# Split bias and low-rank constant rows staged through DRAM and loaded into the stacks during phase 1; adapter product padded to a full 128×128 matmul

A Trainium2 kernel in raw Bass, reviewed for correctness before it was run.

## The reference

~~~python
import numpy as np
import jax
import jax.numpy as jnp
def _softmax(x, axis=-1):
    return jax.nn.softmax(x, axis=axis)
def _gelu(x):
    return jax.nn.gelu(x, approximate=True)
def _silu(x):
    return jax.nn.silu(x)
def _sigmoid(x):
    return jax.nn.sigmoid(x)
def _layernorm(x, axis=-1, eps=1e-05):
    m = jnp.mean(x, axis=axis, keepdims=True)
    v = jnp.var(x, axis=axis, keepdims=True)
    return (x - m) / jnp.sqrt(v + eps)
def _scatter_add(tgt, idx, src, axis=0):
    return tgt.at[idx].add(src)
def _segment_sum(src, seg, n):
    return jax.ops.segment_sum(src, seg, n)
kernel_name = 'mk_cond_resid_d4_seqx_r4_e90b1c'
def setup_inputs(seed: int=0):
    np.random.seed(seed)
    _w = jnp.asarray
    def _rec_inputs():
        import jax
        import jax.numpy as jnp
        _rk = jax.random.key(seed)
        x = -0.0003929 + 0.9999 * jax.random.normal(jax.random.fold_in(_rk, 1), (128, 64, 1024), jnp.float32)
        _lenS = 64 - jax.random.randint(jax.random.fold_in(_rk, 7), (128,), 0, max(1, 64 // 4) + 1, jnp.int32)
        _lenS2 = 64 - jax.random.randint(jax.random.fold_in(_rk, 8), (128,), 0, max(1, 64 // 4) + 1, jnp.int32)
        itok_B_8_3872 = jax.random.randint(jax.random.fold_in(_rk, 11), (128,), 8, 3873, jnp.int32)
        itok_B_0_15 = jax.random.randint(jax.random.fold_in(_rk, 12), (128,), 0, 16, jnp.int32)
        itok_B_6_15 = jax.random.randint(jax.random.fold_in(_rk, 13), (128,), 6, 16, jnp.int32)
        itok_B_0_2 = jax.random.randint(jax.random.fold_in(_rk, 14), (128,), 0, 3, jnp.int32)
        return (x, itok_B_8_3872, itok_B_0_15, itok_B_6_15, itok_B_0_2)
    x, itok_B_8_3872, itok_B_0_15, itok_B_6_15, itok_B_0_2 = _rec_inputs()
    def _L0_cond_setup():
        import math
        import jax, jax.numpy as jnp
        import numpy as np
        H, N, B, L = (64, 64, 16, 1024)
        DT_MIN, DT_MAX = (0.001, 0.1)
        def _get_kernel(log_dt, C, log_A_real, A_imag, length):
            Cc = C[..., 0] + 1j * C[..., 1]
            dt = jnp.exp(log_dt)
            A = -jnp.exp(log_A_real) + 1j * A_imag
            dtA = A * dt[:, None]
            P = dtA[:, :, None] * jnp.arange(length, dtype=jnp.float32)
            Cs = Cc * (jnp.exp(dtA) - 1.0) / A
            K = 2.0 * jnp.einsum('hn,hnl->hl', Cs, jnp.exp(P)).real
            return K
        key = jax.random.key(seed)
        ks = jax.random.split(key, 6)
        u = jax.random.normal(ks[0], (B, H, L), dtype=jnp.float32)
        length = jax.random.randint(ks[1], (B,), 0, L)
        log_dt = jax.random.uniform(ks[2], (H,), dtype=jnp.float32) * (math.log(DT_MAX) - math.log(DT_MIN)) + math.log(DT_MIN)
        C = jax.random.normal(ks[3], (H, N, 2), dtype=jnp.float32)
        log_A_real = jnp.log(0.5 * jnp.ones((H, N), dtype=jnp.float32))
        A_imag = math.pi * jnp.broadcast_to(jnp.arange(N, dtype=jnp.float32), (H, N))
        D = jax.random.normal(ks[4], (H,), dtype=jnp.float32)
        return {'u': u, 'length': length, 'log_dt': log_dt, 'C': C, 'log_A_real': log_A_real, 'A_imag': A_imag, 'D': D}
    _L0_cond_all = _L0_cond_setup()
    _L0_cond_in = {k: v for k, v in _L0_cond_all.items() if k in ('log_dt', 'C', 'log_A_real', 'A_imag', 'D')}
    del _L0_cond_all
    def _L1_cond_setup():
        import jax, jax.numpy as jnp
        import numpy as np
        B, C, T = (64, 64, 1024)
        S, D = (16, 64)
        key = jax.random.key(seed)
        k1, k2, k3 = jax.random.split(key, 3)
        x = jax.random.normal(k1, (B, C, T), dtype=jnp.float32)
        condition = jax.random.randint(k2, (B,), 0, S, dtype=jnp.int64)
        bound = float(np.sqrt(6.0 / C))
        weights = jax.random.uniform(k3, (S, C, D), dtype=jnp.float32, minval=-bound, maxval=bound)
        return {'x': x, 'condition': condition, 'weights': weights}
    _L1_cond_all = _L1_cond_setup()
    _L1_cond_in = {k: v for k, v in _L1_cond_all.items() if k in ('weights',)}
    del _L1_cond_all
    def _L2_cond_setup():
        import jax, jax.numpy as jnp
        import numpy as np
        B, S, D_IN, D_OUT = (4, 512, 1024, 1024)
        RANK, MAX_LORAS = (16, 32)
        key = jax.random.key(seed)
        ks = jax.random.split(key, 6)
        x = jax.random.normal(ks[0], (B, S, D_IN), dtype=jnp.float32)
        adapter_ids = jax.random.randint(ks[1], (B,), 0, MAX_LORAS)
        base_weight = jax.random.normal(ks[2], (D_OUT, D_IN), dtype=jnp.float32) * D_IN ** (-0.5)
        base_bias = jax.random.normal(ks[3], (D_OUT,), dtype=jnp.float32) * 0.01
        lora_A_w = jax.random.normal(ks[4], (MAX_LORAS, RANK, D_IN), dtype=jnp.float32) * D_IN ** (-0.5)
        lora_B_w = jax.random.normal(ks[5], (MAX_LORAS, D_OUT, RANK), dtype=jnp.float32) * RANK ** (-0.5)
        return {'x': x, 'adapter_ids': adapter_ids, 'base_weight': base_weight, 'base_bias': base_bias, 'lora_A_w': lora_A_w, 'lora_B_w': lora_B_w}
    _L2_cond_all = _L2_cond_setup()
    _L2_cond_in = {k: v for k, v in _L2_cond_all.items() if k in ('base_weight', 'base_bias', 'lora_A_w', 'lora_B_w')}
    del _L2_cond_all
    def _L3_cond_setup():
        import jax, jax.numpy as jnp
        import numpy as np
        B, S, D_IN, D_OUT = (4, 512, 1024, 1024)
        R, NUM_LABELERS = (32, 5)
        LORA_SCALING = 16 / 32
        key = jax.random.key(seed)
        k1, k2, k3, k4, k5 = jax.random.split(key, 5)
        x = jax.random.normal(k1, (B, S, D_IN), dtype=jnp.float32)
        labeler_index = jax.random.randint(k2, (B,), 0, NUM_LABELERS, dtype=jnp.int64)
        W = jax.random.normal(k3, (D_OUT, D_IN), dtype=jnp.float32) * 0.02
        lora_A = jax.random.normal(k4, (NUM_LABELERS, D_IN, R), dtype=jnp.float32) * 0.02
        lora_B_w = jax.random.normal(k5, (D_OUT, R), dtype=jnp.float32) * 0.02
        return {'x': x, 'labeler_index': labeler_index, 'W': W, 'lora_A': lora_A, 'lora_B_w': lora_B_w}
    _L3_cond_all = _L3_cond_setup()
    _L3_cond_in = {k: v for k, v in _L3_cond_all.items() if k in ('W', 'lora_A', 'lora_B_w')}
    del _L3_cond_all
    return {'x': x, 'itok_B_8_3872': itok_B_8_3872, 'itok_B_0_15': itok_B_0_15, 'itok_B_6_15': itok_B_6_15, 'itok_B_0_2': itok_B_0_2, 'L0_cond_log_dt': _L0_cond_in['log_dt'], 'L0_cond_C': _L0_cond_in['C'], 'L0_cond_log_A_real': _L0_cond_in['log_A_real'], 'L0_cond_A_imag': _L0_cond_in['A_imag'], 'L0_cond_D': _L0_cond_in['D'], 'L1_cond_weights': _L1_cond_in['weights'], 'L2_cond_base_weight': _L2_cond_in['base_weight'], 'L2_cond_base_bias': _L2_cond_in['base_bias'], 'L2_cond_lora_A_w': _L2_cond_in['lora_A_w'], 'L2_cond_lora_B_w': _L2_cond_in['lora_B_w'], 'L3_cond_W': _L3_cond_in['W'], 'L3_cond_lora_A': _L3_cond_in['lora_A'], 'L3_cond_lora_B_w': _L3_cond_in['lora_B_w']}
def reference(x, itok_B_8_3872, itok_B_0_15, itok_B_6_15, itok_B_0_2, L0_cond_log_dt, L0_cond_C, L0_cond_log_A_real, L0_cond_A_imag, L0_cond_D, L1_cond_weights, L2_cond_base_weight, L2_cond_base_bias, L2_cond_lora_A_w, L2_cond_lora_B_w, L3_cond_W, L3_cond_lora_A, L3_cond_lora_B_w):
    import jax
    import jax.numpy as jnp
    def _L0_cond_ref(u, length, log_dt, C, log_A_real, A_imag, D):
        import math
        import jax, jax.numpy as jnp
        import numpy as np
        H, N, B, L = (64, 64, 16, 1024)
        DT_MIN, DT_MAX = (0.001, 0.1)
        def _get_kernel(log_dt, C, log_A_real, A_imag, length):
            Cc = C[..., 0] + 1j * C[..., 1]
            dt = jnp.exp(log_dt)
            A = -jnp.exp(log_A_real) + 1j * A_imag
            dtA = A * dt[:, None]
            P = dtA[:, :, None] * jnp.arange(length, dtype=jnp.float32)
            Cs = Cc * (jnp.exp(dtA) - 1.0) / A
            K = 2.0 * jnp.einsum('hn,hnl->hl', Cs, jnp.exp(P)).real
            return K
        Bq, Hq, Lq = u.shape
        mask = (jnp.arange(Lq) < length[:, None]).astype(u.dtype)
        u_m = u * mask[:, None, :]
        kernel = _get_kernel(log_dt, C, log_A_real, A_imag, Lq)
        n = 2 * Lq
        k_f = jnp.fft.rfft(kernel, n=n)
        u_f = jnp.fft.rfft(u_m, n=n)
        y = jnp.fft.irfft(u_f * k_f, n=n)[..., :Lq]
        y = y + u_m * D[:, None]
        return y * mask[:, None, :]
    def _L1_cond_ref(x, condition, weights):
        import jax, jax.numpy as jnp
        import numpy as np
        B, C, T = (64, 64, 1024)
        S, D = (16, 64)
        W = weights[condition]
        return jnp.einsum('bct,bcd->bdt', x, W)
    def _L2_cond_ref(x, adapter_ids, base_weight, base_bias, lora_A_w, lora_B_w):
        import jax, jax.numpy as jnp
        import numpy as np
        B, S, D_IN, D_OUT = (4, 512, 1024, 1024)
        RANK, MAX_LORAS = (16, 32)
        result = jnp.einsum('bsd,od->bso', x, base_weight) + base_bias
        A = lora_A_w[adapter_ids]
        Bw = lora_B_w[adapter_ids]
        h = jnp.einsum('bsd,brd->bsr', x, A)
        lora_out = jnp.einsum('bsr,bor->bso', h, Bw)
        result = result + lora_out
        return result.astype(x.dtype)
    def _L3_cond_ref(x, labeler_index, W, lora_A, lora_B_w):
        import jax, jax.numpy as jnp
        import numpy as np
        B, S, D_IN, D_OUT = (4, 512, 1024, 1024)
        R, NUM_LABELERS = (32, 5)
        LORA_SCALING = 16 / 32
        base = jnp.einsum('bsi,oi->bso', x, W)
        labelers_A = lora_A[labeler_index]
        low = jnp.einsum('bsi,bir->bsr', x, labelers_A)
        delta = jnp.einsum('bsr,or->bso', low, lora_B_w) * LORA_SCALING
        return base + delta
    x = x + _L0_cond_ref(x, itok_B_8_3872, L0_cond_log_dt, L0_cond_C, L0_cond_log_A_real, L0_cond_A_imag, L0_cond_D)
    x = x + _L1_cond_ref(x, itok_B_0_15, L1_cond_weights)
    x = x + _L2_cond_ref(x, itok_B_6_15, L2_cond_base_weight, L2_cond_base_bias, L2_cond_lora_A_w, L2_cond_lora_B_w)
    x = x + _L3_cond_ref(x, itok_B_0_2, L3_cond_W, L3_cond_lora_A, L3_cond_lora_B_w)
    return x
_drawn_inputs = setup_inputs
def setup_inputs(seed=0):
    import zlib
    import numpy as np
    out = dict(_drawn_inputs(seed))
    spreads = {'L0_cond_log_A_real': (-0.6931471824645996, 0.2)}
    factors = {'L2_cond_base_bias': 38.274}
    for name, (base, spread) in spreads.items():
        noise = np.random.default_rng([zlib.crc32(name.encode()), seed]).standard_normal(out[name].shape)
        drawn = base * np.exp(spread * noise) if base else spread * noise
        out[name] = jnp.asarray(drawn.astype(out[name].dtype))
    for name, factor in factors.items():
        out[name] = (out[name] * factor).astype(out[name].dtype)
    return out
~~~

## The kernel before

This version passed the check below.

Parts that the change does not touch are left out, as marked.

~~~python
import math
import concourse.bass as bass
from concourse import mybir
F32, F32R = mybir.dt.float32, mybir.dt.float32r
I32, U8 = mybir.dt.int32, mybir.dt.uint8
ALU = mybir.AluOpType
ACT = mybir.ActivationFunctionType
B, C, T = 128, 64, 1024
N = 64
P = 128
K8 = T // P
S1 = 16
A2N, R2 = 32, 16
L3N, R3 = 5, 32
AR, LR = A2N * R2, L3N * R3
G = 32
HB = T // 2
TILES = B // 2
KR = 2 * R2 + 2 * R3
KS = 2 * R2 + R3
KC = 2 * R2 + 2
ROUND = 1.5 * 2.0 ** 23
TWO_PI = 6.283184
LOG2E = 1.4426950408889634
LN2_HI, LN2_LO = 0.693145751953125, 1.4286068203094172e-06
WT = T + KR
GW = 3 * P
GROUPS_OF = ((0, GW), (GW, 2 * GW), (2 * GW, WT))
TAIL = T - 2 * GW
QT = T // 4
TOEP = 3 * QT
TFOLD = 3 * QT - P
RAW0 = TOEP + TFOLD - T
LAYOUT_END = 229368
def program(nc, x, steps, cond, adapter, labeler, log_dt, ssm_c, log_a_real, a_imag, ssm_d,
            mix_w, w2, bias2, lora2_a, lora2_b, w3, lora3_a, lora3_b, out):
    base = (nc.sbuf_base + 63) // 64 * 64
    def at(name, shape, dtype, offset):
        size = math.prod(shape[1:]) * mybir.dt.size(dtype)
        assert base + offset + size <= LAYOUT_END, (name, base + offset + size)
# ... lines 41 to 70 left out
    a3raw, o = at("a3raw", [P, K8, LR], F32, o)
    b3_raw, o_part = at("b3_raw", [P, K8, R3], F32, o)
    part, o_grid = at("part", [P, 4, C], F32, o_part)
    grid, o = at("grid", [P, 2, G], F32, o_grid)
    phase, o = at("phase", [P, 6], F32, o)
    last, o = at("last", [G, 1], F32, o)
    dcol, o = at("dcol", [G, C], F32, o)
    bias_col, o = at("bias_col", [P, K8], F32, o)
    bias_p3, o = at("bias_p3", [P, K8], F32, o)
    lora_a_raw, o = at("lora_a_raw", [P, AR // P, T], F32, o_phase)
    b2_out, o = at("b2_out", [P, 2, T], F32R, o)
    c_out = []
    for i in range(AR // P + 1):
        t, o = at(f"c_out{i}", [P, LR], F32, o)
        c_out.append(t)
    hmask, o = at("hmask", [P, 2 * R2], F32, o)
    hm, o = at("hm", [KS, P], F32, o)
    hc, hs, hrow = [], [], []
    for name, two, shape, dtype in (("hrow", hrow, [P, P], F32), ("hc", hc, [KC, P], F32), ("hs", hs, [2 * KS, 2, P], F32R)):
        for i in range(2):
            t, o = at(f"{name}{i}", shape, dtype, o)
            two.append(t)
    assert o <= o_p3
    stack, o_stacks = [], o_phase
    for i in range(2):
        t, o_stacks = at(f"stack{i}", [2 * KS, 2, T], F32R, o_stacks)
        stack.append(t)
    bias_parts, _ = at("bias_parts", [1, 2, T], F32R, o_stacks)
    o = o_dense1
    def nat(name, cols, dtype=F32, parts=C):
        nonlocal o
        t, o = at(name, [parts, cols], dtype, o)
        return t
    logs, exps = nat("logs", N + 1), nat("exps", N + 1)
    e_k, e_f, e_q, e_2k = (nat(f"e_{n}", N + 1) for n in "kfqs")
    e_i = nat("e_i", N + 1, I32)
    aim, cri = nat("aim", N), nat("cri", 2 * N)
    decay, angle, em1, turns, frac, sin1, sinh, cosm1, zr, zi, den, nr, ni, tmp, tmp2 = (
        nat(f"n_{n}", N) for n in range(15))
    par = nat("par", 4 * 2 * N)
# ... lines 111 to 119 left out
    o = o_p3
    for name, to, count, shape, dtype in (
            ("ut", ut, 2, [P, 2, K8, P], F32R),
            ("dt", dt, 2, [P, 2, 2, P], F32R),
# ... lines 124 to 127 left out
        for i in range(count):
            t, o = at(f"{name}_{i}", shape, dtype, o)
            to.append(t)
    udiff, o = at("udiff", [P, 2, P], F32, o)
    shared_in, o = at("shared_in", [P, QT], F32, o)
    assert o <= o_st + 4 * T
    o = o_p3
    def pair(name, shape, dtype=F32):
        nonlocal o
        two = []
        for i in range(2):
            t, o = at(f"{name}{i}", shape, dtype, o)
            two.append(t)
        return two
    x1_in = pair("x1_in", [P, T])
    x2f = pair("x2f", [P, K8, P])
    x2t = pair("x2t", [P, 2, K8, P], F32R)
    y_out = pair("y_out", [P, T])
    a_gath = pair("a_gath", [P, K8, KR])
    m_gath = pair("m_gath", [P, P])
    c_gath = pair("c_gath", [KC, KR])
    ps = [nc.alloc_psum_tensor(f"ps{i}", [P, T], F32) for i in range(4)]
    kern_d = nc.dram_tensor("kern_d", [C, T + P], F32).ap()
    x1_d = nc.dram_tensor("x1_d", [B, C, T], F32).ap()
    b2_d = nc.dram_tensor("b2_d", [A2N, R2, 2, T], F32).ap()
    c_d = nc.dram_tensor("c_d", [AR + 1, LR], F32).ap()
    def f(ap):
        return ap.bitcast(F32)
    J_W3 = 0
    J_PAR = J_W3 + K8 + 1
    J_D0 = (J_PAR - 1, J_PAR + 1, J_PAR + 2, J_PAR + 3)
    J_A3 = J_D0[-1] + 1
    J_K = J_A3 + K8
    J_D1 = J_K + 2
    J_C = J_D1 + half_t
    J_ROW = J_C + AR // P + 1
    J_B3 = J_ROW + 1
    J_B2 = J_B3 + 1
    JOBS = J_B2 + AR // P
    LA_PS = (2, 3, 1)
    LA_ACT, LA_VECTOR = (4, 5), (0, 1, 2, 3, 6, 7)
    def bank(j):
        return 1 + j % 3 if j < J_D0[0] else j % 4
    def freed(j):
        return j + 1 if j < J_PAR else j
    SMALL, LATER = 3, 7
    CONSTS = 7 + 12 + 1
    FIXED = 3 + 2 * 4 + 5
    sem = nc.alloc_semaphore
    in_small, in_later, in_bias, in_la, in_b2, in_a3, in_b3, in_mix = (
        sem(f"in_{n}") for n in ("small", "later", "bias", "la", "b2", "a3", "b3", "mix"))
    in_w3 = [sem(f"in_w3_{i}") for i in range(K8)]
    in_w2 = [sem(f"in_w2_{i}") for i in range(K8)]
    consts = sem("consts")
    chain = sem("chain")
    pchain = sem("pchain")
    base_ready = sem("base_ready")
    trig_in, trig_out = sem("trig_in"), sem("trig_out")
    part_ready = sem("part_ready")
    fac_sum, fac_mid = sem("fac_sum"), sem("fac_mid")
    la_done, la_vector, la_scalar = sem("la_done"), sem("la_vector"), sem("la_scalar")
    fac_turns, fac_decay = sem("fac_turns"), sem("fac_decay")
    fac_arg, fac_sin, fac_exp = sem("fac_arg"), sem("fac_sin"), sem("fac_exp")
    factors = sem("factors")
    w3_ready, p2_ready = sem("w3_ready"), sem("p2_ready")
    job_done, job_hi = sem("job_done"), sem("job_hi")
    job_free = sem("job_free")
    staged_hi, staged_lo = sem("staged_hi"), sem("staged_lo")
    kern_ready, kern_stored = sem("kern_ready"), sem("kern_stored")
    fixed = sem("fixed")
    stack_copied = sem("stack_copied")
    bias_ready = sem("bias_ready")
    b2_hi, b2_stored = sem("b2_hi"), sem("b2_stored")
    c_stored = sem("c_stored")
    def ready(eng, semaphore, value):
        if not isinstance(value, int) or value > 0:
            eng.wait_ge(semaphore, value)
    x_in = [sem(f"x_in{i}") for i in range(4)]
    x1_stored = [sem(f"x1_stored{i}") for i in range(4)]
    toep_in = [sem(f"toep_in{i}") for i in range(2)]
    toep_hi, toep_lo = sem("toep_hi"), sem("toep_lo")
    ut_ps, ut_hi, ut_lo = sem("ut_ps"), sem("ut_hi"), sem("ut_lo")
    diff_ready, dt_hi, dt_lo = sem("diff_ready"), sem("dt_hi"), sem("dt_lo")
# ... lines 211 to 215 left out
    GROUPS = C // 4
    def over_channels(eng, body):
        for u in range(4):
            body(0, u)
        with eng.Fori(1, GROUPS) as k:
            for u in range(4):
                body(k, u)
    toep_view = bass.AP(tensor=kern_d.tensor, offset=0, ap=[[T + P, C], [1, P], [1, T]])
    b2_rows = b2_d.rearrange("a r h t -> (a r) h t")
    STAGES = [p2[:, :, i * P:(i + 1) * P] for i in range(K8)] + [b2raw[:, :, i * P:(i + 1) * P] for i in range(AR // P)]
    STAGE_JOBS = list(J_D0) + list(range(J_D1, J_D1 + half_t)) + list(range(J_B2, J_B2 + AR // P))
    with nc.Block() as block:
        @block.sync
        def _(sp):
            for to, of in ((logs[:, 0:N], log_a_real), (logs[:, N:N + 1], log_dt.unsqueeze(1)), (aim[:], a_imag)):
                sp.dma_start(to, of).then_inc(in_small, 16)
            def load_p2(i):
                cols = slice(i * P, (i + 1) * P)
                sp.dma_start(p2[:, :, cols], w2.rearrange("(c p) t -> p c t", p=P)[:, :, cols]).then_inc(in_w2[i], 16)
            for i in range(K8):
                cols = slice(i * P, (i + 1) * P)
                sp.dma_start(w3_raw[:, :, cols], w3.rearrange("(c p) d -> p c d", p=P)[:, :, cols]).then_inc(in_w3[i], 16)
                if i == 1:
# ... lines 239 to 241 left out
            for i in range(1, K8):
                load_p2(i)
            sp.dma_start(b3t[:], bias2.unsqueeze(0).to_broadcast([P, T])).then_inc(in_bias, 16)
            for c in range(K8):
                sp.dma_start(a3raw[:, c, :].rearrange("p (l r) -> p l r", r=R3),
                             lora3_a.rearrange("l (c p) r -> c p l r", p=P)[c]).then_inc(in_a3, 16)
            for c in range(K8):
                sp.dma_start(b2raw[:, c, :].rearrange("p (a r) -> p a r", r=R2),
                             lora2_b.rearrange("a (c p) r -> c p a r", p=P)[c]).then_inc(in_b2, 16)
            sp.dma_start(b3_raw[:], lora3_b.rearrange("(c p) r -> p c r", p=P)).then_inc(in_b3, 16)
            sp.wait_ge(kern_ready, 1)
            sp.dma_start(kern_d[:, 0:T].rearrange("h (q r) -> q h r", q=G), kern[:]).then_inc(kern_stored, 16)
            sp.wait_ge(job_done, J_C)
            sp.dma_start(lora_a_raw[:], lora2_a.rearrange("(c a) r t -> (a r) c t", c=AR // P)).then_inc(in_la, 16)
            for m in range(AR // P + 1):
                sp.wait_ge(job_free, freed(J_C + m))
                rows = P if m < AR // P else 1
                sp.dma_start(c_d[m * P:m * P + rows], c_out[m][0:rows]).then_inc(c_stored, 16)
            def load_x(k, u):
                if not isinstance(k, int) or k > 0:
                    sp.wait_ge(x1_stored[u], 16 * k)
                sp.dma_start(xt[u][:], x[:, bass.ds(4 * k + u, 1), :].squeeze(1)).then_inc(x_in[u], 16)
            def load_toep(k, u):
                h = 4 * k + u
                ready(sp, toep_hi, h - 1)
                ready(sp, toep_lo, h - 1)
                ready(sp, dt_lo, h - 1)
                sp.dma_start(toep_raw[u % 2][:, RAW0:], toep_view[bass.ds(h, 1), :, :].squeeze(0)).then_inc(toep_in[u % 2], 16)
            def store_x1(k, u):
                sp.wait_ge(x1_ready, 4 * k + u + 1)
                sp.dma_start(x1_d[:, bass.ds(4 * k + u, 1), :].squeeze(1), xt[u][:]).then_inc(x1_stored[u], 16)
            sp.wait_ge(kern_stored, 32)
            for half in range(2):
                sp.dma_start(mix[C * half:C * half + C], mix_w.rearrange("s c d -> c s d")).then_inc(in_mix, 16)
            sp.wait_ge(job_done, J_B3 + 1)
            load_toep(0, 0)
            for m in range(AR // P):
                if m == AR // P - 2:
                    sp.wait_ge(job_done, JOBS - 1)
                    load_x(0, 0)
                sp.wait_ge(job_free, freed(J_B2 + m))
                sp.dma_start(b2_rows[m * P:(m + 1) * P], f(b2_out[:])).then_inc(b2_stored, 16)
            sp.wait_ge(job_done, JOBS)
            for u in range(1, 3):
                load_x(0, u)
                load_toep(0, u)
            def channel(k, u, loads=True):
                if loads or u < 1:
                    load_toep(k + (u + 3) // 4, (u + 3) % 4)
                    load_x(k + (u + 3) // 4, (u + 3) % 4)
                store_x1(k, u)
            for u in range(4):
                channel(0, u)
            with sp.Fori(1, GROUPS - 1) as k:
                for u in range(4):
                    channel(k, u)
            for u in range(4):
                channel(GROUPS - 1, u, loads=False)
                if u == 2:
                    sp.wait_ge(fixed, FIXED)
                    for to, of in ((stack[1][B3_ROWS], stack[0][B3_ROWS]),
                                   (stack[1][KS + 2 * R2:2 * KS, 0], stack[0][KS + 2 * R2:2 * KS, 0]),
                                   (stack[0][KS:KS + 2, 1], bias_parts[:]), (stack[1][KS:KS + 2, 1], bias_parts[:])):
                        sp.dma_start(f(to), f(of)).then_inc(stack_copied, 16)
            sp.wait_ge(stack_copied, 16 * 4)
            for u in range(4):
                sp.wait_ge(x1_stored[u], 16 * GROUPS)
            sp.wait_ge(b2_stored, 16 * (AR // P))
            sp.wait_ge(c_stored, 16 * (AR // P + 1))
        @block.gpsimd
        def _(pool):
            made = [0]
            def const(ins):
                made[0] += 1
                ins.then_inc(consts, 1)
                pool.wait_ge(consts, made[0])
            const(nc.gpsimd.memset(ident[:], 0.0))
            const(nc.gpsimd.affine_select(ident[:], ident[:], pattern=[[-1, P]], base=0, channel_multiplier=1,
                                          compare_op=ALU.not_equal, fill=1.0))
            const(nc.gpsimd.iota(grid[:, 0, :], pattern=[[-G, G]], base=G * (G - 1), channel_multiplier=0,
                                 allow_small_or_imprecise_dtypes=True))
            const(nc.gpsimd.iota(grid[:, 1, :], pattern=[[-1, G]], base=G - 1, channel_multiplier=0,
                                 allow_small_or_imprecise_dtypes=True))
            const(nc.gpsimd.memset(last[:], 0.0))
            const(nc.gpsimd.affine_select(last[:], last[:], pattern=[[0, 1]], base=1 - G, channel_multiplier=1,
# ... lines 327 to 332 left out
            const(nc.gpsimd.iota(ramp[:], pattern=[[1, T]], base=0, channel_multiplier=0,
                                 allow_small_or_imprecise_dtypes=True))
            assert made[0] == CONSTS
            steps_done = [0]
# ... lines 337 to 341 left out
            def stage_low(n):
                pool.wait_ge(staged_hi, n + 1)
                tt(staged[n % 2][:, 1], STAGES[n], f(staged[n % 2][:, 0]), ALU.subtract).then_inc(staged_lo, 1)
            def add_identity(weights, landed, added, i):
                block_of = weights[:, i, i * P:(i + 1) * P]
# ... lines 347 to 379 left out
            def toep_low(k, u):
                h = 4 * k + u
                pool.wait_ge(toep_hi, h + 1)
                nc.gpsimd.tensor_tensor(toep[u % 2][:, 1, 0:T], toep_raw[u % 2][:, :RAW0 - 1:-1], f(toep[u % 2][:, 0, 0:T]),
                                        ALU.subtract).then_inc(toep_lo, 1)
            def fold(k, u):
                k, u = k + u // 4, u % 4
# ... lines 387 to 390 left out
                tt(raw[:, RAW0:TFOLD], raw[:, 2 * RAW0:RAW0 + TFOLD], raw[:, 2 * RAW0 + QT:RAW0 + TFOLD + QT], ALU.add).then_inc(folded, 1)
            def channel(k, u, ahead=True):
                toep_low(k, u)
                if ahead:
# ... lines 395 to 409 left out
        def _(act):
            def trig(to, scale, bias):
                nc.scalar.activation(to, to, ACT.Sin, scale=scale, bias=bias).then_inc(fac_sin, 1)
            for to, of in ((cri[:], ssm_c.rearrange("h n c -> h (n c)")), (lens_i[:], steps.unsqueeze(1)),
                           (dcol[:], ssm_d.unsqueeze(0).to_broadcast([G, C])),
                           (bias8[:], bias2.rearrange("(c p) -> c p", p=P)),
                           (index[:, 0:B], cond.unsqueeze(0)), (index[:, B:2 * B], adapter.unsqueeze(0)),
                           (index[:, 2 * B:3 * B], labeler.unsqueeze(0))):
                act.dma_start(to, of).then_inc(in_later, 16)
            def high(j, to, of):
                act.wait_ge(job_done, j + 1)
                nc.scalar.activation(to, of, ACT.Copy).then_inc(job_hi, 1)
            def stage_high(n):
                if n < K8:
# ... lines 424 to 455 left out
            act.wait_ge(fac_decay, 2)
            nc.scalar.activation(fac_t[:], fac_t[:], ACT.Exp).then_inc(fac_exp, 1)
            act.wait_ge(fac_arg, 3)
            trig(fac_w[:], -TWO_PI, phase[:, 5:6])
            act.wait_ge(kern_stored, 32)
            for i in range(half_t):
                stage_high(half_t + i + 2)
                high(J_D1 + i, dense1[:, 0, i, 0:T], ps[(J_D1 + i) % 4][:])
            for m in range(AR // P):
                act.wait_ge(job_done, J_B2 + m + 1)
                if m >= 1:
                    act.wait_ge(b2_stored, 16 * m)
                nc.scalar.activation(b2_out[:, 0], ps[(J_B2 + m) % 4][:], ACT.Copy).then_inc(b2_hi, 1)
                if m + K8 + 2 < len(STAGES):
                    stage_high(m + K8 + 2)
            def split_high(k, u):
                h = 4 * k + u
                act.wait_ge(folded, h + 1)
                ready(act, conv_done, h - 1)
                nc.scalar.activation(tri[u % 2][:], toep_raw[u % 2][:, :TOEP + TFOLD - P - 1:-1], ACT.Copy).then_inc(tri_ready, 1)
                nc.scalar.activation(toep[u % 2][:, 0], toep_raw[u % 2][:, ::-1], ACT.Copy).then_inc(toep_hi, 1)
                act.wait_ge(ut_ps, h + 1)
                xp = ps[0][:].rearrange("p (i b) -> p i b", i=K8)
                nc.scalar.activation(utf[u % 2][:, 0:2], xp[:, 2:4], ACT.Copy)
                nc.scalar.activation(ut[u % 2][:, 0], xp, ACT.Copy).then_inc(ut_hi, 1)
                nc.scalar.activation(utf[u % 2][:, 2], xp[:, K8 - 1], ACT.Copy).then_inc(utf_ready, 1)
                if isinstance(h, int) and h == 0:
                    for i in LA_ACT:
                        act.wait_ge(la_done, i + 1)
                        nc.scalar.activation(lora2_in[:, i, :], ps[LA_PS[i % 3]][:, 0:AR], ACT.Copy).then_inc(la_scalar, 1)
                act.wait_ge(diff_ready, h + 1)
                nc.scalar.activation(dt[u % 2][:, 0], udiff[:], ACT.Copy).then_inc(dt_hi, 1)
            act.wait_ge(job_done, JOBS)
            over_channels(act, split_high)
        @block.vector
        def _(dve):
            count = [0]
# ... lines 493 to 497 left out
            highs = [0]
            def low(j, to, of, high):
                highs[0] += 1
                dve.wait_ge(job_hi, highs[0])
                tt(to, of, f(high), ALU.subtract).then_inc(job_free, 1)
            def p3_low(i):
                low(J_W3 + i, p3[:, 1, i, :], ps[bank(J_W3 + i)][:], p3[:, 0, i, :])
# ... lines 505 to 524 left out
            dve.wait_ge(chain, count[0])
            tt(frac[:], turns[:], tmp[:], ALU.subtract).then_inc(trig_in, 1)
            p3_low(0)
            p3_low(1)
# ... lines 529 to 570 left out
            link(tt(both(3), twice(tmp), twice(tmp2), ALU.add))
            nc.vector.tensor_copy(lens[:], lens_i[:]).then_inc(base_ready, 1)
            dve.wait_ge(base_ready, 1)
            dve.wait_ge(consts, CONSTS)
# ... lines 575 to 584 left out
            link(nc.vector.tensor_copy(part[:], ps[J_PAR % 4][:, 0:4 * C].rearrange("p (j h) -> p j h", j=4)))
            nc.vector.tensor_copy(bias_col[:], ps[J_PAR % 4][:, 4 * C:4 * C + K8]).then_inc(part_ready, 1)
            def reduced(to, of, j):
                link(ts(to, of, phase[:, j:j + 1], ROUND, ALU.add, ALU.add))
                stt(to, to, ROUND, of, ALU.subtract, ALU.subtract).then_inc(fac_arg, 1)
            bias_products(2, 5)
            dve.wait_ge(fac_turns, 1)
            reduced(fac_u[:], fac_v[:], 0)
            bias_products(5, K8)
            nc.vector.memset(waste[:, 0:1], 0.0).then_inc(bias_ready, 1)
            def dense0_low(i):
                low(J_D0[i], dense0[:, 1, i, 0:T], ps[J_D0[i] % 4][:], dense0[:, 0, i, 0:T])
# ... lines 597 to 610 left out
            dense0_low(3)
            def copied(j, to, of, scale=None):
                dve.wait_ge(job_done, j + 1)
                if scale is None:
                    return nc.vector.tensor_copy(to, of)
                return ts(to, of, scale, None, ALU.mult)
            for i in range(K8):
                copied(J_A3 + i, lora3_in[:, i, :], ps[(J_A3 + i) % 4][:, 0:LR]).then_inc(job_free, 1)
                if i == 0:
                    dve.wait_ge(fac_turns, 2)
# ... lines 621 to 625 left out
            for i in range(2):
                j = J_K + i
                dve.wait_ge(job_done, j + 1)
                nc.vector.tensor_copy(kern[:, i * C // 2:(i + 1) * C // 2, :],
                                      ps[j % 4][0:G, :].rearrange("q (h r) -> q h r", r=G)).then_inc(job_free, 1)
            dve.wait_ge(job_free, freed(J_K + 1))
            link(ts(dcol[:], dcol[:], 1.0, last[:], ALU.add, ALU.mult))
            tt(kern[:, :, G - 1], kern[:, :, G - 1], dcol[:], ALU.add).then_inc(kern_ready, 1)
            for i in range(half_t):
                low(J_D1 + i, dense1[:, 1, i, 0:T], ps[(J_D1 + i) % 4][:], dense1[:, 0, i, 0:T])
            for m in range(AR // P + 1):
                rows = P if m < AR // P else 1
                copied(J_C + m, c_out[m][0:rows], ps[(J_C + m) % 4][0:rows, 0:LR]).then_inc(job_free, 1)
            copied(J_ROW, b3t[0:1], ps[J_ROW % 4][0:1, :]).then_inc(job_free, 1)
            copied(J_B3, b3t[B3_ROWS], ps[J_B3 % 4][0:R3, :], 0.5).then_inc(job_free, 1)
            made = [0]
            def fix(ins):
                made[0] += 1
                ins.then_inc(fixed, 1)
                dve.wait_ge(fixed, made[0])
            fix(nc.vector.memset(hmask[:], 0.0))
            for b in range(2):
                fix(nc.vector.memset(hmask[b * C:(b + 1) * C, b * R2:(b + 1) * R2], 1.0))
            for v in range(2):
                fix(nc.vector.memset(hrow[v][:], 0.0))
                for b in range(2):
                    fix(nc.vector.tensor_copy(hc[v][2 * R2:KC, b * C:(b + 1) * C],
                                              ident[2 * R2:KC, 2 * R2 + b:2 * R2 + b + 1].to_broadcast([2, C])))
                fix(nc.vector.memset(f(hs[v][KS:KS + 2, 1]), 1.0))
            for m in range(AR // P):
                dve.wait_ge(b2_hi, m + 1)
                tt(b2_out[:, 1], ps[(J_B2 + m) % 4][:], f(b2_out[:, 0]), ALU.subtract).then_inc(job_free, 1)
            def a2_copied(i):
                dve.wait_ge(la_done, i + 1)
                nc.vector.tensor_copy(lora2_in[:, i, :], ps[LA_PS[i % 3]][:, 0:AR]).then_inc(la_vector, 1)
            def transposed_low(k, u):
                h = 4 * k + u
                dve.wait_ge(utf_ready, h + 1)
                tt(ut[u % 2][:, 1], ps[0][:].rearrange("p (i b) -> p i b", i=K8), f(ut[u % 2][:, 0]),
                   ALU.subtract).then_inc(ut_lo, 1)
                dve.wait_ge(toep_hi, h + 1)
                tt(toep[u % 2][:, 1, T:], toep_raw[u % 2][:, RAW0 - 1::-1], f(toep[u % 2][:, 0, T:]), ALU.subtract)
                ready(dve, dt_lo, h)
                tt(udiff[:], ps[0][:, 0:QT].rearrange("p (i b) -> p i b", i=2), utf[u % 2][:, 0:2], ALU.subtract).then_inc(diff_ready, 1)
                dve.wait_ge(dt_hi, h + 1)
                tt(dt[u % 2][:, 1], udiff[:], f(dt[u % 2][:, 0]), ALU.subtract).then_inc(dt_lo, 1)
            def masked(k, u):
                h = 4 * k + u
                y, shared = ps[2 + u % 2], ps[1][:, (u % 2) * HB:(u % 2) * HB + QT]
                dve.wait_ge(conv_done, h + 1)
                ready(dve, unfold_done, h)
                nc.vector.tensor_copy(shared_in[:], shared).then_inc(shared_out, 1)
                dve.wait_ge(chain, mask_made)
                nc.vector.copy_predicated(xt[u][:, 0:HB], mask[:, 0:HB], y[:, 0:HB])
                dve.wait_ge(shared_out, h + 1)
                tt(y[:, HB:HB + QT], y[:, HB:HB + QT], shared_in[:], ALU.add)
                tt(y[:, HB + QT:T], y[:, HB + QT:T], shared_in[:], ALU.subtract).then_inc(unfold_done, 1)
                dve.wait_ge(unfold_done, h + 1)
                dve.sem_inc(mask_begun, 1)
                nc.vector.copy_predicated(xt[u][:, HB:T], mask[:, HB:T], y[:, HB:T]).then_inc(x1_ready, 1)
            def channel(k, u, ahead=True):
                if ahead:
                    transposed_low(k + (u + 1) // 4, (u + 1) % 4)
                masked(k, u)
            for i in (0, 1, 2, 3):
                a2_copied(i)
            transposed_low(0, 0)
            for i in (6, 7):
                a2_copied(i)
            for u in range(4):
                channel(0, u)
            with dve.Fori(1, GROUPS - 1) as k:
                for u in range(4):
                    channel(k, u)
            dve.wait_ge(b2_stored, 16 * (AR // P))
            constant = (((stack[0][B3_ROWS, 0], b3t[B3_ROWS], None), (stack[0][B3_ROWS, 1], b3t[B3_ROWS], stack[0][B3_ROWS, 0])),
                        ((stack[0][KS + 2 * R2:2 * KS, 0], b3t[B3_ROWS], None),),
                        ((bias_parts[:, 0], b3t[0:1], None), (bias_parts[:, 1], b3t[0:1], bias_parts[:, 0])))
            for u in range(4):
                channel(GROUPS - 1, u, ahead=u < 3)
                if u < 3:
                    for to, of, high in constant[u]:
                        fix(nc.vector.tensor_copy(to, of) if high is None else tt(to, of, f(high), ALU.subtract))
            assert made[0] == FIXED
        @block.tensor
        def _(pe):
            mm = nc.tensor.matmul
            PASSES = ((0, 0), (0, 1), (1, 0))
            def job(j):
                if j < J_D0[0]:
                    if j >= 3:
                        pe.wait_ge(job_free, freed(j - 3))
                elif j < J_D0[0] + 4:
                    pass
                elif j - 4 == J_PAR:
                    pe.wait_ge(part_ready, 1)
                else:
                    pe.wait_ge(job_free, freed(j - 4))
                return ps[bank(j)]
            def over_chunks(out_ap, lhs, rhs):
                for i in range(K8):
                    ins = mm(out_ap, lhs(i), rhs(i), start=i == 0, stop=i == K8 - 1)
                return ins
            stages = [0]
            def split_job(j, between=None):
                n = stages[0]
                stages[0] += 1
# ... lines 733 to 753 left out
            for c in range(K8):
                if c + 3 < K8:
                    transpose_w3(c + 3)
                pe.wait_ge(job_free, freed(J_W3 + c))
                pe.wait_ge(staged_lo, 1)
                for half in range(2):
# ... lines 760 to 814 left out
            def convolve(k, u):
# ... lines 816 to 840 left out
                ins.then_inc(conv_done, 1)
            pe.wait_ge(job_free, freed(JOBS - 2))
            assert (JOBS - 2) % 4 == 0
            transpose_x(0, 0)
            pe.wait_ge(in_la, 16)
            for i in range(K8):
                t = ps[LA_PS[i % 3]]
                if i == 2:
                    pe.wait_ge(job_free, freed(JOBS - 1))
                if i - 3 in LA_ACT:
                    pe.wait_ge(la_scalar, LA_ACT.index(i - 3) + 1)
                elif i >= 3:
                    pe.wait_ge(la_vector, LA_VECTOR.index(i - 3) + 1)
                for c in range(AR // P):
                    ins = nc.tensor.transpose(t[:, c * P:(c + 1) * P], lora_a_raw[:, c, i * P:(i + 1) * P], ident[:])
                ins.then_inc(la_done, 1)
            pe.wait_ge(la_scalar, len(LA_ACT))
            pe.wait_ge(la_vector, len(LA_VECTOR))
            def channel(k, u, ahead=True):
                if ahead:
                    transpose_x(k + (u + 1) // 4, (u + 1) % 4)
# ... lines 862 to 883 left out
    PAIRS = TILES // 2
# ... lines 885 to 899 left out
    with nc.Block() as block:
        @block.sync
        def _(sp):
# ... lines 903 to 907 left out
            def load_stack(k, v):
# ... lines 909 to 911 left out
                for b in range(2):
# ... lines 913 to 915 left out
                    cols = slice(2 * R2, KS)
                    sp.dma_start(f(stack[v][rows]), b2_d[bass.ds(a, 1)].squeeze(0)).then_inc(stack_landed[v], 16)
                    sp.dma_start(f(stack[v][KS + b * R2:KS + (b + 1) * R2, 0]),
                                 b2_d[bass.ds(a, 1), :, 0, :].squeeze(0)).then_inc(stack_landed[v], 16)
                    sp.dma_start(c_gath[v][rows, cols], c_adapters[bass.ds(a, 1), :, bass.ds(l * R3, R3)].squeeze(0)).then_inc(c_landed[v], 16)
                    sp.dma_start(c_gath[v][2 * R2 + b:2 * R2 + b + 1, cols], c_d[AR:AR + 1, bass.ds(l * R3, R3)]).then_inc(c_landed[v], 16)
            def tile(k, v):
                if exists(k, v + 2):
# ... lines 924 to 939 left out
        def _(pool):
            for v in range(2):
                nc.gpsimd.memset(m_gath[v][:], 0.0).then_inc(gfixed, 1)
            for v in range(2):
                nc.gpsimd.memset(c_gath[v][:], 0.0).then_inc(c_zeroed, 1)
            pool.wait_ge(gfixed, 2)
            pool.wait_ge(c_zeroed, 2)
# ... lines 947 to 1014 left out
        def _(dve):
            tt = nc.vector.tensor_tensor
            def x2_copy(k, v):
# ... lines 1018 to 1020 left out
                ready(dve, x2_lo, n - 1)
                nc.vector.tensor_copy(x2f[v][:], ps[0][:].rearrange("p (i m) -> p i m", i=K8)).then_inc(x2_copied, 1)
                dve.wait_ge(x2_hi, n + 1)
                tt(x2t[v][:, 1], x2f[v][:], f(x2t[v][:, 0]), ALU.subtract).then_inc(x2_lo, 1)
            def adapter_inputs(k, v):
                n = 2 * k + v
# ... lines 1027 to 1029 left out
                for b in range(2):
                    rows = slice(b * C, (b + 1) * C)
                    nc.vector.tensor_copy(hrow[v][rows, 2 * R2:KS], low[rows, 2 * R2 + b * R3:2 * R2 + (b + 1) * R3])
                tt(hrow[v][:, 0:2 * R2], low[:, 0:2 * R2], hmask[:], ALU.mult).then_inc(hrow_ready, 1)
                dve.wait_ge(h_turned, n + 1)
                ready(dve, h_ps, n - 1)
                turned = ps[1][0:KS, v * HB + P:v * HB + 2 * P]
                ready(dve, h_lo, n)
                nc.vector.tensor_copy(hm[:], turned)
                nc.vector.tensor_copy(hc[v][0:2 * R2], turned[0:2 * R2]).then_inc(h2_ready, 1)
            def low_rank(k, v):
                n = 2 * k + v
                dve.wait_ge(h_ps, n + 1)
                dve.wait_ge(h2_ready, n + 1)
                tt(hm[2 * R2:KS], hm[2 * R2:KS], ps[1][2 * R2:KS, v * HB + 2 * P:v * HB + 3 * P], ALU.add).then_inc(h_sum, 1)
                dve.wait_ge(h_sum, n + 1)
                ready(dve, y_ps, n - 1)
                nc.vector.tensor_copy(hs[v][0:KS], hm[:].unsqueeze(1).to_broadcast([KS, 2, P])).then_inc(h_hi, 1)
                dve.wait_ge(h_hi, n + 1)
                tt(hs[v][KS:2 * KS, 0], hm[:], f(hs[v][0:KS, 0]), ALU.subtract).then_inc(h_lo, 1)
            def tile(k, v):
                if exists(k, v + 1):
# ... lines 1052 to 1061 left out
                tail = y_out[v][:, T - TAIL:T]
                tt(tail, tail, ps[3][:, HB:HB + TAIL], ALU.add).then_inc(y_right, 1)
            x2_copy(0, 0)
            over_tiles(dve, tile)
        @block.tensor
        def _(pe):
            mm = nc.tensor.matmul
            PASSES = ((0, 0), (0, 1), (1, 0))
            def mixing(k, v):
# ... lines 1071 to 1074 left out
                ready(pe, x2_copied, n)
                for i in range(K8):
                    ins = mm(ps[0][:, i * P:(i + 1) * P], x1_in[v][:, i * P:(i + 1) * P], m_gath[v][:], start=True, stop=True)
                ins.then_inc(x2_ps, 1)
            def turn(k, v):
                n = 2 * k + v
                pe.wait_ge(hrow_ready, n + 1)
                ready(pe, h_sum, n - 1)
                nc.tensor.transpose(ps[1][:, v * HB + P:v * HB + 2 * P], hrow[v][:], ident[:]).then_inc(h_turned, 1)
            def adapters(k, v):
                pe.wait_ge(c_landed[v], 64 * k + 64)
                pe.wait_ge(h2_ready, 2 * k + v + 1)
                mm(ps[1][0:KR, v * HB + 2 * P:v * HB + 3 * P], c_gath[v][:], hc[v][:], start=True, stop=True).then_inc(h_ps, 1)
            def dense(k, v):
                n = 2 * k + v
                outs = (ps[2][:, 0:GW], ps[2][:, HB:HB + GW], ps[3][:, 0:WT - 2 * GW])
                def group(g, chunks):
                    first, end = GROUPS_OF[g]
                    for i in chunks:
                        w = (dense0, dense1)[i // half_t]
                        for a, b in PASSES:
                            ins = mm(outs[g], x2t[v][:, a, i, :], w[:, b, i % half_t, first:end],
                                     start=i == a == b == 0, stop=g == 2 and i == K8 - 1 and a == 1)
                    return ins
                pe.wait_ge(x2_lo, n + 1)
# ... lines 1100 to 1111 left out
                pe.wait_ge(stack_landed[v], 64 * k + 64)
                for j, rows in ((0, 2 * KS), (1, KS + 2)):
                    for g, to in enumerate((outs[0], outs[1], ps[3][:, HB:HB + TAIL])):
                        first = GROUPS_OF[g][0]
# ... lines 1116 to 1124 left out
_INS = ["x", "itok_B_8_3872", "itok_B_0_15", "itok_B_6_15", "itok_B_0_2", "L0_cond_log_dt", "L0_cond_C",
        "L0_cond_log_A_real", "L0_cond_A_imag", "L0_cond_D", "L1_cond_weights", "L2_cond_base_weight",
        "L2_cond_base_bias", "L2_cond_lora_A_w", "L2_cond_lora_B_w", "L3_cond_W", "L3_cond_lora_A", "L3_cond_lora_B_w"]
def kernel(**inputs):
# ... lines 1129 to 1133 left out
    for name in _INS:
        a = np.ascontiguousarray(inputs[name])
        arrays[f"in_{name}"] = a
        args.append(nc.dram_tensor(f"in_{name}", a.shape, mybir.dt.from_np(a.dtype), kind="ExternalInput").ap())
    args.append(nc.dram_tensor("out_0", (B, C, T), F32, kind="ExternalOutput").ap())
# ... lines 1139 to 1142 left out
~~~

## The change

The constant rows of the two `stack` buffers (the scaled third-layer LoRA B and the bias row, each split into high and low F32R parts) are now computed once, right after job `J_B3`. They use `b2_out` as scratch and go out to the small DRAM tensors `b3_d` and `row_d`. The sync engine loads them into both stacks after the first channel group, so the last group no longer carries Vector work and SBUF copies for them. The small adapter matmul is widened from 34×96 to 128×128 by zero-filling `hc` and `c_gath`.

~~~diff
--- before.py
+++ after.py
@@ -85,18 +85,17 @@
         c_out.append(t)
     hmask, o = at("hmask", [P, 2 * R2], F32, o)
     hm, o = at("hm", [KS, P], F32, o)
     hc, hs, hrow = [], [], []
-    for name, two, shape, dtype in (("hrow", hrow, [P, P], F32), ("hc", hc, [KC, P], F32), ("hs", hs, [2 * KS, 2, P], F32R)):
+    for name, two, shape, dtype in (("hrow", hrow, [P, P], F32), ("hc", hc, [P, P], F32), ("hs", hs, [2 * KS, 2, P], F32R)):
         for i in range(2):
             t, o = at(f"{name}{i}", shape, dtype, o)
             two.append(t)
     assert o <= o_p3
     stack, o_stacks = [], o_phase
     for i in range(2):
         t, o_stacks = at(f"stack{i}", [2 * KS, 2, T], F32R, o_stacks)
         stack.append(t)
-    bias_parts, _ = at("bias_parts", [1, 2, T], F32R, o_stacks)
     o = o_dense1
     def nat(name, cols, dtype=F32, parts=C):
         nonlocal o
         t, o = at(name, [parts, cols], dtype, o)
@@ -144,14 +143,16 @@
     x2t = pair("x2t", [P, 2, K8, P], F32R)
     y_out = pair("y_out", [P, T])
     a_gath = pair("a_gath", [P, K8, KR])
     m_gath = pair("m_gath", [P, P])
-    c_gath = pair("c_gath", [KC, KR])
+    c_gath = pair("c_gath", [P, P])
     ps = [nc.alloc_psum_tensor(f"ps{i}", [P, T], F32) for i in range(4)]
     kern_d = nc.dram_tensor("kern_d", [C, T + P], F32).ap()
     x1_d = nc.dram_tensor("x1_d", [B, C, T], F32).ap()
     b2_d = nc.dram_tensor("b2_d", [A2N, R2, 2, T], F32).ap()
     c_d = nc.dram_tensor("c_d", [AR + 1, LR], F32).ap()
+    b3_d = nc.dram_tensor("b3_d", [R3, 2, T], F32).ap()
+    row_d = nc.dram_tensor("row_d", [2, T], F32).ap()
     def f(ap):
         return ap.bitcast(F32)
     J_W3 = 0
     J_PAR = J_W3 + K8 + 1
@@ -171,9 +172,9 @@
     def freed(j):
         return j + 1 if j < J_PAR else j
     SMALL, LATER = 3, 7
     CONSTS = 7 + 12 + 1
-    FIXED = 3 + 2 * 4 + 5
+    FIXED = 3 + 2 * 5
     sem = nc.alloc_semaphore
     in_small, in_later, in_bias, in_la, in_b2, in_a3, in_b3, in_mix = (
         sem(f"in_{n}") for n in ("small", "later", "bias", "la", "b2", "a3", "b3", "mix"))
     in_w3 = [sem(f"in_w3_{i}") for i in range(K8)]
@@ -194,8 +195,9 @@
     job_free = sem("job_free")
     staged_hi, staged_lo = sem("staged_hi"), sem("staged_lo")
     kern_ready, kern_stored = sem("kern_ready"), sem("kern_stored")
     fixed = sem("fixed")
+    split_const, const_stored = sem("split_const"), sem("const_stored")
     stack_copied = sem("stack_copied")
     bias_ready = sem("bias_ready")
     b2_hi, b2_stored = sem("b2_hi"), sem("b2_stored")
     c_stored = sem("c_stored")
@@ -256,8 +258,11 @@
             for m in range(AR // P + 1):
                 sp.wait_ge(job_free, freed(J_C + m))
                 rows = P if m < AR // P else 1
                 sp.dma_start(c_d[m * P:m * P + rows], c_out[m][0:rows]).then_inc(c_stored, 16)
+            sp.wait_ge(split_const, 4)
+            sp.dma_start(row_d.unsqueeze(0), f(b2_out[0:1])).then_inc(const_stored, 16)
+            sp.dma_start(b3_d, f(b2_out[B3_ROWS])).then_inc(const_stored, 16)
             def load_x(k, u):
                 if not isinstance(k, int) or k > 0:
                     sp.wait_ge(x1_stored[u], 16 * k)
                 sp.dma_start(xt[u][:], x[:, bass.ds(4 * k + u, 1), :].squeeze(1)).then_inc(x_in[u], 16)
@@ -291,24 +296,23 @@
                     load_x(k + (u + 3) // 4, (u + 3) % 4)
                 store_x1(k, u)
             for u in range(4):
                 channel(0, u)
+            sp.wait_ge(la_done, K8)
+            sp.wait_ge(b2_stored, 16 * (AR // P))
+            sp.wait_ge(c_stored, 16 * (AR // P + 1))
+            for v in range(2):
+                for to, of in ((stack[v][B3_ROWS], b3_d), (stack[v][KS + 2 * R2:2 * KS, 0], b3_d[:, 0]),
+                               (stack[v][KS:KS + 2, 1], row_d)):
+                    sp.dma_start(f(to), of).then_inc(stack_copied, 16)
             with sp.Fori(1, GROUPS - 1) as k:
                 for u in range(4):
                     channel(k, u)
             for u in range(4):
                 channel(GROUPS - 1, u, loads=False)
-                if u == 2:
-                    sp.wait_ge(fixed, FIXED)
-                    for to, of in ((stack[1][B3_ROWS], stack[0][B3_ROWS]),
-                                   (stack[1][KS + 2 * R2:2 * KS, 0], stack[0][KS + 2 * R2:2 * KS, 0]),
-                                   (stack[0][KS:KS + 2, 1], bias_parts[:]), (stack[1][KS:KS + 2, 1], bias_parts[:])):
-                        sp.dma_start(f(to), f(of)).then_inc(stack_copied, 16)
-            sp.wait_ge(stack_copied, 16 * 4)
+            sp.wait_ge(stack_copied, 16 * 6)
             for u in range(4):
                 sp.wait_ge(x1_stored[u], 16 * GROUPS)
-            sp.wait_ge(b2_stored, 16 * (AR // P))
-            sp.wait_ge(c_stored, 16 * (AR // P + 1))
         @block.gpsimd
         def _(pool):
             made = [0]
             def const(ins):
@@ -464,8 +468,10 @@
             for m in range(AR // P):
                 act.wait_ge(job_done, J_B2 + m + 1)
                 if m >= 1:
                     act.wait_ge(b2_stored, 16 * m)
+                else:
+                    act.wait_ge(const_stored, 32)
                 nc.scalar.activation(b2_out[:, 0], ps[(J_B2 + m) % 4][:], ACT.Copy).then_inc(b2_hi, 1)
                 if m + K8 + 2 < len(STAGES):
                     stage_high(m + K8 + 2)
             def split_high(k, u):
@@ -637,8 +643,14 @@
                 rows = P if m < AR // P else 1
                 copied(J_C + m, c_out[m][0:rows], ps[(J_C + m) % 4][0:rows, 0:LR]).then_inc(job_free, 1)
             copied(J_ROW, b3t[0:1], ps[J_ROW % 4][0:1, :]).then_inc(job_free, 1)
             copied(J_B3, b3t[B3_ROWS], ps[J_B3 % 4][0:R3, :], 0.5).then_inc(job_free, 1)
+            dve.wait_ge(job_free, freed(J_B3))
+            for rows in (slice(0, 1), B3_ROWS):
+                nc.vector.tensor_copy(b2_out[rows, 0], b3t[rows]).then_inc(split_const, 1)
+            dve.wait_ge(split_const, 2)
+            for rows in (slice(0, 1), B3_ROWS):
+                tt(b2_out[rows, 1], b3t[rows], f(b2_out[rows, 0]), ALU.subtract).then_inc(split_const, 1)
             made = [0]
             def fix(ins):
                 made[0] += 1
                 ins.then_inc(fixed, 1)
@@ -647,8 +659,9 @@
             for b in range(2):
                 fix(nc.vector.memset(hmask[b * C:(b + 1) * C, b * R2:(b + 1) * R2], 1.0))
             for v in range(2):
                 fix(nc.vector.memset(hrow[v][:], 0.0))
+                fix(nc.vector.memset(hc[v][:], 0.0))
                 for b in range(2):
                     fix(nc.vector.tensor_copy(hc[v][2 * R2:KC, b * C:(b + 1) * C],
                                               ident[2 * R2:KC, 2 * R2 + b:2 * R2 + b + 1].to_broadcast([2, C])))
                 fix(nc.vector.memset(f(hs[v][KS:KS + 2, 1]), 1.0))
@@ -696,17 +709,10 @@
                 channel(0, u)
             with dve.Fori(1, GROUPS - 1) as k:
                 for u in range(4):
                     channel(k, u)
-            dve.wait_ge(b2_stored, 16 * (AR // P))
-            constant = (((stack[0][B3_ROWS, 0], b3t[B3_ROWS], None), (stack[0][B3_ROWS, 1], b3t[B3_ROWS], stack[0][B3_ROWS, 0])),
-                        ((stack[0][KS + 2 * R2:2 * KS, 0], b3t[B3_ROWS], None),),
-                        ((bias_parts[:, 0], b3t[0:1], None), (bias_parts[:, 1], b3t[0:1], bias_parts[:, 0])))
             for u in range(4):
                 channel(GROUPS - 1, u, ahead=u < 3)
-                if u < 3:
-                    for to, of, high in constant[u]:
-                        fix(nc.vector.tensor_copy(to, of) if high is None else tt(to, of, f(high), ALU.subtract))
             assert made[0] == FIXED
         @block.tensor
         def _(pe):
             mm = nc.tensor.matmul
@@ -1083,9 +1089,9 @@
                 nc.tensor.transpose(ps[1][:, v * HB + P:v * HB + 2 * P], hrow[v][:], ident[:]).then_inc(h_turned, 1)
             def adapters(k, v):
                 pe.wait_ge(c_landed[v], 64 * k + 64)
                 pe.wait_ge(h2_ready, 2 * k + v + 1)
-                mm(ps[1][0:KR, v * HB + 2 * P:v * HB + 3 * P], c_gath[v][:], hc[v][:], start=True, stop=True).then_inc(h_ps, 1)
+                mm(ps[1][:, v * HB + 2 * P:v * HB + 3 * P], c_gath[v][:], hc[v][:], start=True, stop=True).then_inc(h_ps, 1)
             def dense(k, v):
                 n = 2 * k + v
                 outs = (ps[2][:, 0:GW], ps[2][:, HB:HB + GW], ps[3][:, 0:WT - 2 * GW])
                 def group(g, chunks):
~~~

## The check

The check is the build for the chip, then a run in the instruction-level simulator with its race detector on. The run must end, and the outputs must be finite and agree with the reference within bounds. The ways it can end:

A. it passes
B. a data race: two accesses to the same memory (SBUF, PSUM or DRAM) that nothing orders, a PSUM bank conflict among them
C. a semaphore race: a wait that different increments can meet, or an increment or clear that is not ordered with a wait and can change what the wait sees
D. deadlock or hang: instructions wait on each other for ever, whether the build finds the cycle, the simulator stops, or the run times out
E. NaN or inf turns up in an output or on the way
F. wrong values: finite, but they differ from the reference by more than the check allows
G. a read of memory that was never written or still holds another tile's data, or an access out of bounds
H. the build refuses the kernel: no space, an operand or instruction that the hardware rules do not allow, or a check of the builder such as low-precision accumulation
I. the chip stops the program with an error

## The review, before the run

**`b2_out` as scratch (highest risk).**
- Vector writes `b2_out[rows, 0]`, then `b2_out[rows, 1]`. SP reads both by DMA. ACT then overwrites the buffer at `m == 0`.
- Vector's read of its own `b3t` writes is held by `dve.wait_ge(job_free, freed(J_B3))`. `J_PAR` gives no `job_free`, so the count after `J_B3` is exactly `J_B3`, which is what `freed` returns.
- Low after high: `dve.wait_ge(split_const, 2)`, with only two increments before it.
- DMA after both: `sp.wait_ge(split_const, 4)`, out of four in all.
- ACT after the DMAs: `act.wait_ge(const_stored, 32)`, two DMAs of 16. Vector's later `b2_out[:, 1]` write follows through `b2_hi`, as it already did for `b2_stored`.
- The write now comes earlier than ACT's first one, so older data in those bytes matters. The copy sits behind `job_done` of `J_B3`, so the D0, D1, C, ROW and B3 operands have been consumed. `b2raw` cannot overlap `b2_out`, because the old code already wrote all of `b2_out` while later B2 stages were unread.

**Deadlock.**
- SP now blocks on `split_const` before the `mix` loads and `load_toep(0, 0)`.
- `J_ROW` and `J_B3` need inputs whose loads SP issued earlier, plus bank releases from Vector.
- The `mix` loads already came after the `J_C` stores, so nothing up to `J_C` could have needed them.
- ACT's new wait depends on SP, which at that point needs only Vector. Stages 8 and 9 are made in ACT's D1 loop, before that wait. No cycle.

**DRAM round trip.**
- `const_stored` reaches SP through ACT, `b2_hi`, Vector and `job_free`, all before SP stores `b2_out` and waits `b2_stored` at 64. The reads of `b3_d` and `row_d` are therefore ordered after the writes.
- Shapes agree: `[1,2,T]` into `row_d.unsqueeze(0)`, `[32,2,T]` into `b3_d`, then `[32,2,T]`, `[32,T]` and `[2,T]` into each stack.
- `row_d` rows 0 and 1 are high and low, landing on partitions 64 and 65 of plane 1, as before.

**Early writes to `stack`.**
- Two stacks of 8192 bytes cover exactly the 16384 bytes of `lora_a_raw`.
- The last reader is the PE transposes; SP waits `la_done` at `K8` = 8, which is all eight increments.
- The phase 1 channel buffers shown here start at `o_p3`, beyond this region. Phase 2 loads touch only the adapter rows.
- `stack_copied` is 6 × 16 = 96 and is waited in full before the block ends. `b2_stored` (64) and `c_stored` (80) are still waited, only earlier.

**`hc` and `c_gath`.**
- `hc` keeps 512 bytes per partition, so nothing behind it moves. The memset precedes the identity copies into rows 32–33, and each `fix` waits.
- Rows 34–127 are zero and are not rewritten. `c_gath` is fully zeroed by Pool before its loads. The products that rows 34–127 add are 0 × 0, and no unwritten byte is read.
- `c_gath` grows by 128 bytes in each of two slots. The phase 2 buffers now total 49152 bytes from `o_p3`, inside the roughly 65536 bytes that `p3` spans.
- `FIXED` is 3 + 2×5 = 13: three for `hmask`, five per `v`. The assertion holds.

**PSUM.**
- The output now also covers partitions 96–127 of `ps[1]`, columns 256–383 of bank `v`. `turn` already writes all partitions of that bank.
- Vector's reads of the turned tile finish before `h2_ready`, which PE waits on. The sum read comes after `h_ps`.
- `start=True` now clears written-bits in the fourth quadrant too. The old matmul already cleared the first three, so an open group in those quadrants would already have been damaged.

**Numerics.** Same rounding to F32R and same subtraction for the low part. The store and reload are bit copies.

**Least trusted place.** The hidden layout under `b2_out`, and under `hc` on partitions 34–127, at the new write times. `hrow`, adjacent and full height, is cleared at the same moment and passed before.

Chances: A 0.88, B 0.04, C 0.01, D 0.02, E 0.01, F 0.02, G 0.01, H 0.01, I 0.00.

Forecast: A.

## The result

The version passed the check. It also gave the right result on a Trainium2 chip.

## An earlier try

An earlier version of this change deadlocked:

~~~text
DeadlockException: Deadlock detected!
simulate(): machine quiescent with 66 timeline(s) still parked — deadlock:
  core 0 I-1092: parked on SemWait { wait: SyncWait { sync_type: semaphore, id: 146, ant_name: Some("job_free"), wait_mode: sem_ge_imm, wait_value: Some(34), wait_reg: None }, receive_overhead_ns: 7 }
  core 0 I-1093: parked on DeviceAcquire { device: Engine { engine: DVE, component: WAIT_STAGE }, role: OTHER, parts: DeviceParts { mask: 65535, mode: 0 } }
  core 0 I-1095: parked on DeviceAcquire { device: Engine { engine: DVE, component: WAIT_STAGE }, role: OTHER, parts: DeviceParts { mask: 65535, mode: 0 } }
  core 0 I-1096: parked on DeviceAcquire { device: Engine { engine: DVE, component: WAIT_STAGE }, role: OTHER, parts: DeviceParts { mask: 65535, mode: 0 } }
  core 0 I-1097: parked on DeviceAcquire { device: Engine { engine: DVE, component: WAIT_STAGE }, role: OTHER, parts: DeviceParts { mask: 65535, mode: 0 } }
  core 0 I-1099: parked on DeviceAcquire { device: Engine { engine: DVE, component: WAIT_STAGE }, role: OTHER, parts: DeviceParts { mask: 65535, mode: 0 } }
[cut]
~~~

From that version to this one:

~~~diff
--- before.py
+++ after.py
@@ -638,19 +638,19 @@
             link(ts(dcol[:], dcol[:], 1.0, last[:], ALU.add, ALU.mult))
             tt(kern[:, :, G - 1], kern[:, :, G - 1], dcol[:], ALU.add).then_inc(kern_ready, 1)
             for i in range(half_t):
                 low(J_D1 + i, dense1[:, 1, i, 0:T], ps[(J_D1 + i) % 4][:], dense1[:, 0, i, 0:T])
             for m in range(AR // P + 1):
                 rows = P if m < AR // P else 1
                 copied(J_C + m, c_out[m][0:rows], ps[(J_C + m) % 4][0:rows, 0:LR]).then_inc(job_free, 1)
             copied(J_ROW, b3t[0:1], ps[J_ROW % 4][0:1, :]).then_inc(job_free, 1)
             copied(J_B3, b3t[B3_ROWS], ps[J_B3 % 4][0:R3, :], 0.5).then_inc(job_free, 1)
-            dve.wait_ge(job_free, freed(J_B3 + 1))
+            dve.wait_ge(job_free, freed(J_B3))
             for rows in (slice(0, 1), B3_ROWS):
                 nc.vector.tensor_copy(b2_out[rows, 0], b3t[rows]).then_inc(split_const, 1)
             dve.wait_ge(split_const, 2)
             for rows in (slice(0, 1), B3_ROWS):
                 tt(b2_out[rows, 1], b3t[rows], f(b2_out[rows, 0]), ALU.subtract).then_inc(split_const, 1)
             made = [0]
             def fix(ins):
                 made[0] += 1
                 ins.then_inc(fixed, 1)
~~~

## Why

**The wait before the scratch writes decides between hang and pass.** `J_PAR` is 9 and gives no `job_free`, so `freed(j)` returns `j` from there on. The earlier try parked on `job_free` at 34, which was `freed(J_B3 + 1)`, so `J_B3` is 33 and `J_B2` is 34. When Vector has finished `copied(J_B3, b3t[B3_ROWS], ...)`, jobs 0 to 33 less `J_PAR` have given 33 increments. `dve.wait_ge(job_free, freed(J_B3))` asks for exactly 33.

The earlier try asked for 34. The waiter came first in Vector's code. The 34th increment belongs to `J_B2` and is made further down in the same queue, by `tt(b2_out[:, 1], ps[(J_B2 + m) % 4][:], f(b2_out[:, 0]), ALU.subtract).then_inc(job_free, 1)` at `m == 0`. Vector therefore waited for its own later instruction, and I-1093 and those after it are printed as parked in the DVE wait stage. By the code, SP would then stay at `split_const` 4 and ACT at `const_stored` 32, but the printed text is cut before any such line.

A wait of 32 would err the other way. It covers the `J_ROW` copy but not the `J_B3` copy, so the first read of `b3t[B3_ROWS]` would have no wait behind its writer (not run). The page on VectorE in the Trainium skill says that back-to-back order on that engine does not make a read after write safe.

**`b2_out` as scratch.** `dve.wait_ge(split_const, 2)` holds the subtractions behind both copies. `sp.wait_ge(split_const, 4)` holds both stores behind all four writes. `act.wait_ge(const_stored, 32)` holds ACT's first full write of `b2_out[:, 0]` behind both stores; each store gives 16. Without that line ACT could overwrite rows that SP is still reading (not run).

**`b3_d` and `row_d`.** SP never waits on `const_stored` itself. The order reaches it through ACT's wait, `b2_hi`, Vector's subtraction, `job_free` at 34, and SP's `sp.wait_ge(job_free, freed(J_B2 + m))`. All of that precedes the stack loads. Relying only on SP's queue order would not do: the DMA page of the Trainium skill says that two DMAs on one queue are not ordered.

**The stacks.** Each takes 8192 bytes per partition from `o_phase`, and together they cover the 16384 bytes of `lora_a_raw`. `sp.wait_ge(la_done, K8)` asks for all eight groups of four transposes before the loads. Six loads give 96, and `sp.wait_ge(stack_copied, 16 * 6)` takes them all. A leftover `16 * 4` would have asked for only 64 of those 96 (not run).

**The padded product.** `memset(hc[v][:], 0.0)` comes before the copies into rows 32 and 33, and Pool zeroes all of `c_gath`. Rows 34 to 127 add only zero products. Without either fill the wider contraction would read bytes of an older tenant or bytes never written (not run). `FIXED` is 3 + 2 × 5 = 13, matching the calls.

**Not settled.** Only the wait value is tested by a pair of runs. The other orderings rest on reading the code and on a pass with the race detector on. Part of the layout and several phase 2 readers are left out, so what else lies under the early writes cannot be checked line by line.

## On a chip

The version also gave the right result on a Trainium2 chip, but one right run does not prove every ordering at every timing. The widened matmul now writes the fourth quadrant of its bank as well, and the PSUM page of the Trainium skill says that two engines in one bank and quadrant at once raise a collision error; Vector's printed phase 2 reads of that bank, `turned` and the sum in `low_rank`, lie on partitions 0 to 63, and the waits on `h_turned`, `h2_ready`, `h_ps` and `h_sum` keep them apart from `turn` and `adapters`. Whether a line left out reads the fourth quadrant cannot be seen.

## The review in hindsight

The forecast was right. The step that decided it was "`J_PAR` gives no `job_free`, so the count after `J_B3` is exactly `J_B3`, which is what `freed` returns", because one more than that is the deadlock of the earlier try. The review checked that the count is reached without saying that Vector itself makes the next increment further down, which is why the value has no room upwards.

The deadlock section followed the new waits from SP to Vector and from ACT to SP and found no cycle, which the run bears out. Calling the hidden layout the least trusted place was fair, since those lines are left out. The place where an earlier try really broke was the wait value. No real flaw.

## What to carry to other kernels

When an engine waits on a semaphore that it also increments, count the increments that stand before the wait in that engine's own code. If the wait can be met only by an increment that stands after it, the engine parks for ever. Helpers that turn a job number into a count, with a job that gives no increment, are a place to work the value out by hand. When a scratch buffer gets an earlier use, look for a wait that holds the next writer behind the last reader, and for a DRAM round trip follow completion semaphores, since queue order does not order a DMA that reads bytes behind the DMA that writes them.
